# A change to a kernel

A Trainium2 kernel in raw Bass. Each change is traced through the code before it is run; then its result is given, and at the end why.

## The inputs

From the reference program:

~~~python
kernel_name = 'mk_vit_tower_cls_d4_tok_img256_r4_ffa447'
~~~

The reference program's inputs, by name, type and shape:

~~~text
x: float32 [2, 64, 128, 64]
cls_tok: float32 [1, 1, 64]
L0_tok_W: float32 [64, 1152]
L0_attn_x_mix: float32 [6, 64]
L0_attn_W_r: float32 [64, 64]
L0_attn_W_k: float32 [64, 64]
L0_attn_W_v: float32 [64, 64]
L0_attn_W_o: float32 [64, 64]
L0_attn_A_w: float32 [64, 64]
L0_attn_B_w: float32 [64, 64]
L0_attn_b_w: float32 [64]
L0_attn_A_a: float32 [64, 64]
L0_attn_B_a: float32 [64, 64]
L0_attn_b_a: float32 [64]
L0_attn_A_g: float32 [64, 128]
L0_attn_B_g: float32 [128, 64]
L0_attn_k_k: float32 [64]
L0_attn_k_a: float32 [64]
L0_attn_r_k: float32 [64]
L0_attn_gn_w: float32 [64]
L0_attn_gn_b: float32 [64]
L0_ffn_attention_mask: float32 [8, 1, 1, 1024]
L0_ffn_wr: float32 [64, 1]
L0_ffn_br: float32 [1]
L0_ffn_w1: float32 [64, 256]
L0_ffn_b1: float32 [256]
L0_ffn_w2: float32 [256, 64]
L0_ffn_b2: float32 [64]
L1_attn_Wq: float32 [64, 64]
L1_attn_bq: float32 [64]
L1_attn_Wk: float32 [64, 64]
L1_attn_bk: float32 [64]
L1_attn_Wv: float32 [64, 64]
L1_attn_bv: float32 [64]
L1_ffn_ln1_w: float32 [64]
L1_ffn_ln2_w: float32 [64]
L1_ffn_wq: float32 [64, 64]
L1_ffn_wk: float32 [32, 64]
L1_ffn_wv: float32 [32, 64]
L1_ffn_wo: float32 [64, 64]
L1_ffn_router_w: float32 [8, 64]
L1_ffn_w1: float32 [8, 170, 64]
L1_ffn_w2: float32 [8, 64, 170]
L1_ffn_w3: float32 [8, 170, 64]
L2_attn_w_qkv: float32 [192, 64]
L2_attn_w_proj: float32 [64, 64]
L2_attn_qn_w: float32 [2]
L2_attn_kn_w: float32 [2]
L2_ffn_router_w: float32 [32, 64]
L2_ffn_router_b: float32 [32]
L2_ffn_W1: float32 [32, 64, 16]
L2_ffn_b1: float32 [32, 16]
L2_ffn_W2: float32 [32, 16, 64]
L2_ffn_b2: float32 [32, 64]
L3_attn_wq: float32 [512, 65]
L3_attn_wv: float32 [512, 65]
L3_attn_wk: float32 [8, 64]
L3_attn_fanout_w: float32 [64, 65]
L3_attn_a2a: int32 [255]
L3_ffn_gate_w: float32 [64, 8]
L3_ffn_gate_b: float32 [8]
L3_ffn_w1: float32 [8, 64, 256]
L3_ffn_b1: float32 [8, 256]
L3_ffn_w2: float32 [8, 256, 64]
L3_ffn_b2: float32 [8, 64]
~~~

## The kernel

This version passes the check below. Parts that the changes do not touch are left out, as marked.

~~~python
from contextlib import ExitStack
import numpy as np
import concourse.bass as bass
from concourse import mybir
ALU = mybir.AluOpType
ACT = mybir.ActivationFunctionType
F32 = mybir.dt.float32
I32 = mybir.dt.int32
BF16 = mybir.dt.bfloat16
AX = mybir.AxisListType
B = 2
D = 64
SEQ = 1025
P = 114
NT = 9
T = B * NT
PADSEQ = P * NT
COLS = B * PADSEQ
GRP = 3 * P
NG = T // 3
# ... lines 21 to 24 left out
LEVELS = (2, 4, 8, 16, 32)
PATTERN = ("DAPDADADDPDADADA", "DAPDADAPDADADPDA", "DAPDADADDPDADADA", "DAPDADAPDADADPDA")
class Chain:
    def __init__(self, eng, sem):
        self.eng, self.sem, self.n = eng, sem, 0
    def __call__(self, ins):
        self.n += 1
        ins.then_inc(self.sem, 1)
        self.eng.wait_ge(self.sem, self.n)
def constants():
    c = {}
    ident = np.eye(128, dtype=np.float32)
# ... lines 37 to 104 left out
def bc(ap, n):
    return ap.unsqueeze(1).to_broadcast([ap.shape[0], n, ap.shape[1]])
def bcl(ap, w):
    return ap.unsqueeze(2).to_broadcast([ap.shape[0], ap.shape[1], w])
class Core:
    def __init__(self, nc, A, ctx):
        self.nc, self.A, self.ctx = nc, A, ctx
        self.ps = ctx.enter_context(nc.psum_tensor("ps", [128, 8, 512], F32))
        self.h = self.sb("h", [P, T, D])
        self.ident = self.sb("ident", [128, 128])
        self.written = nc.alloc_semaphore(name="out_written")
        self.sems = []
    def sb(self, name, shape, dt=F32, ctx=None):
        return (ctx or self.ctx).enter_context(self.nc.sbuf_tensor(name, shape, dt))
    def sem(self, name):
        self.sems.append(self.nc.alloc_semaphore(name=name))
        return self.sems[-1]
# ... lines 122 to 127 left out
def row(ap, n):
    return ap.unsqueeze(0).to_broadcast([n, ap.shape[0]])
def transposes(nc, K, src, rows, cols, done, free=None):
    for g in range(NG):
        if free is not None:
            free(g)
        for j in range(3):
            ins = nc.tensor.transpose(K.ps[0:cols, g, j * rows:(j + 1) * rows], src(3 * g + j),
                                      K.ident[0:rows, 0:rows])
        ins.then_inc(done, 1)
def pair_transposes(nc, K, x, done):
    for u in range(T // 2):
        ins = nc.tensor.transpose(K.ps[:, u // 3, (u % 3) * P:(u % 3 + 1) * P],
                                  x[:, 2 * u:2 * u + 2, :].rearrange("p a b -> p (a b)"), K.ident[0:P, 0:P])
        if u % 3 == 2:
            ins.then_inc(done, 1)
def layernorm_dve(nc, dve, link, x, out, tmp, st, var_ready, std_ready, eps=1e-5):
    w = x.shape[2]
    link(nc.vector.tensor_reduce(st[:, 0, :], x, AX.X, ALU.add))
    link(nc.vector.tensor_scalar(st[:, 0, :], st[:, 0, :], 1.0 / w, None, ALU.mult))
    link(nc.vector.tensor_tensor(out, x, bcl(st[:, 0, :], w), ALU.subtract))
    link(nc.vector.tensor_tensor(tmp, out, out, ALU.mult))
    link(nc.vector.tensor_reduce(st[:, 1, :], tmp, AX.X, ALU.add))
    nc.vector.tensor_scalar(st[:, 1, :], st[:, 1, :], 1.0 / w, eps, ALU.mult, ALU.add).then_inc(var_ready, 1)
    dve.wait_ge(std_ready, 1)
    link(nc.vector.reciprocal(st[:, 3, :], st[:, 2, :]))
    link(nc.vector.tensor_tensor(out, out, bcl(st[:, 3, :], w), ALU.mult))
def root_act(nc, act, st, var_ready, std_ready, n=1):
    act.wait_ge(var_ready, n)
    nc.scalar.activation(st[:, 2, :], st[:, 1, :], ACT.Sqrt).then_inc(std_ready, 1)
def stage_embed(nc, K, A):
    with ExitStack() as ctx:
        sb = lambda n, s: K.sb("em_" + n, s, ctx=ctx)
        sem = lambda n: K.sem("em_" + n)
# ... lines 162 to 166 left out
        XT = sb("XT", [128, COLS])
# ... lines 168 to 170 left out
        emb_ps, emb_sb, tr_ps, edge_ok = sem("emb_ps"), sem("emb_sb"), sem("tr_ps"), sem("edge_ok")
        h_ok = sem("h_ok")
        ps = K.ps
        x = A["x"]
        with nc.Block() as block:
            @block.sync
            def _(sp):
                W = A["L0_tok_W"].rearrange("(a g) (s c) -> g s a c", g=4, c=64)
# ... lines 179 to 224 left out
                def turn(g):
                    for j in range(3):
                        t = 3 * g + j
                        ins = nc.tensor.matmul(ps[0:P, g % 3, j * 64:(j + 1) * 64], XT[:, t * P:(t + 1) * P], id2[:],
                                               start=True, stop=True)
                    ins.then_inc(tr_ps, 1)
# ... lines 231 to 255 left out
        sb = lambda n, s: K.sb("rw_" + n, s, ctx=outer)
        TM = sb("TM", [P, T, 384])
        pre = dict(rows=sb("rows", [P, 5, 64]), rel=sb("rel", [P, 2, P]), sums=sb("sums", [P, 2]),
                   mask4=sb("mask4", [P, 4, P]), half=sb("half", [P, 8, 64]),
                   scaled_in=K.sem("rw_scaled_in"), chunks_in=K.sem("rw_chunks_in"))
# ... lines 261 to 274 left out
        sb = lambda n, s: K.sb("rp_" + n, s, ctx=ctx)
        sem = lambda n: K.sem("rp_" + n)
        ps, ident = K.ps, K.ident
        x2 = sb("x2", [P, T, 128])
        tmp = sb("tmp", [P, T, 64])
        st = sb("st", [P, 4, T])
        S = sb("S", [128, 2, PADSEQ + 1])
# ... lines 282 to 287 left out
        w_in, mix_in, z_ok, wmix = sem("w_in"), sem("mix_in"), sem("zeros"), sem("wmix")
        chain, var_ready, std_ready, x_ready, x_twice = (sem("chain"), sem("var"), sem("std"), sem("x"), sem("x_twice"))
        tr_ps, s_top, s_bot = sem("tr_ps"), sem("s_top"), sem("s_bottom")
# ... lines 291 to 394 left out
        sb = lambda n, s: K.sb("rs_" + n, s, ctx=ctx)
        sem = lambda n: K.sem("rs_" + n)
        ps, ident = K.ps, K.ident
        rows, rel, sums, c_in = pre["rows"], pre["rel"], pre["sums"], pre["scaled_in"]
        Bt, Kt = BK[:, :, 0], BK[:, :, 1]
        kk = sb("kk", [P, T, 64])
        tmp = sb("tmp", [P, T, 64])
# ... lines 402 to 409 left out
        st = sb("st", [P, 4, T])
        lm = sb("lm", [128, NT, 2])
        chain, achain = sem("chain"), sem("achain")
        w_bias, a_bias, gated, nsq, nroot, cum_ps = (sem("w_bias"), sem("a_bias"), sem("gated"), sem("nsq"),
                                                     sem("nroot"), sem("cum_ps"))
        e_ok, scaled, tr_ps, tr_sb, lm_ps = sem("exps"), sem("scaled"), sem("tr_ps"), sem("tr_sb"), sem("lm_ps")
# ... lines 416 to 497 left out
def rwkv_chunks(nc, K, A, TM, QT, Bt, Kt, Y, F, O, pre):
    with ExitStack() as ctx:
        sb = lambda n, s: K.sb("rc_" + n, s, ctx=ctx)
        ps, ident = K.ps, K.ident
        sem = lambda n: K.sem("rc_" + n)
        M4 = sb("M4", [P, T, 4, P])
        XF = sb("XF", [P, T, P])
        mask4, half, c_in = pre["mask4"], pre["half"], pre["chunks_in"]
        sub, eye = half[:, 6], half[:, 7]
# ... lines 507 to 509 left out
        with ExitStack() as inner:
# ... lines 511 to 517 left out
            GRPS = T // 2
# ... lines 519 to 664 left out
        eye = sb("eye", [128, 64])
        eye_ok, hf_sb = sem("eye"), sem("hf_sb")
# ... lines 667 to 767 left out
        sb = lambda n, s: K.sb("ro_" + n, s, ctx=ctx)
        sem = lambda n: K.sem("ro_" + n)
        ps = K.ps
        tmp = sb("tmp", [P, T, 64])
        on = sb("on", [P, T, 64])
        st = sb("st", [P, 4, T])
        gn = sb("gn", [P, 2, 64])
        Wo2 = sb("Wo2", [128, 128])
        OT = sb("OT", [128, 3, GRP])
        z_ok = sem("zeros")
        c_in, chain, var_ready, std_ready = sem("c_in"), sem("chain"), sem("var"), sem("std")
        o_ok, tr_ps, tr_sb, y_ps = sem("o_ok"), sem("tr_ps"), sem("tr_sb"), sem("y_ps")
# ... lines 780 to 822 left out
def stage_depths(nc, K, A):
# ... lines 824 to 826 left out
    PAIRS = T // 2
    with ExitStack() as ctx:
        sb = lambda n, s: K.sb("md_" + n, s, ctx=ctx)
        sem = lambda n: K.sem("md_" + n)
        ps = K.ps
        xn, tmp, st = sb("xn", [P, T, 64]), sb("tmp", [P, T, 64]), sb("st", [P, 4, T])
        wr = sb("wr", [P, 64])
        br = sb("br", [P, 1])
        before = sb("before", [P, P])
        w1, w2 = sb("w1", [128, 256]), sb("w2", [128, 2, 64])
        b1, b2 = sb("b1", [128, 2]), sb("b2", [128, 1])
# ... lines 838 to 843 left out
        XT = sb("XT", [128, PAIRS * P])
        HT = sb("HT", [128, 2, 2, PAIRS * P])
        YT = sb("YT", [128, PAIRS * P])
        c_in, chain, var_ready, std_ready = sem("c_in"), sem("chain"), sem("var"), sem("std")
        x_ok, w_ok, tr_ps, tr_sb, row_ps, row_sb = (sem("x_ok"), sem("w_ok"), sem("tr_ps"), sem("tr_sb"),
                                                    sem("row_ps"), sem("row_sb"))
# ... lines 850 to 992 left out
    H = 8
    with ExitStack() as ctx:
        sb = lambda n, s: K.sb("la_" + n, s, ctx=ctx)
        sem = lambda n: K.sem("la_" + n)
        ps = K.ps
        xn, tmp, st = sb("xn", [P, T, 64]), sb("tmp", [P, T, 64]), sb("st", [P, 4, T])
        Win = sb("Win", [64, 3, 64])
        WT = sb("WT", [65, 192])
        XT = sb("XT", [65, COLS])
# ... lines 1002 to 1013 left out
        D, L = sb("D", [H, 128]), sb("L", [H, 128])
# ... lines 1015 to 1020 left out
        c_in, chain, var_ready, std_ready = sem("c_in"), sem("chain"), sem("var"), sem("std")
        x_ok, wt_ps, wt_sb, tr_ps, tr_sb = sem("x_ok"), sem("wt_ps"), sem("wt_sb"), sem("tr_ps"), sem("tr_sb")
# ... lines 1023 to 1029 left out
        gr_ps, r_ok, cx_ps, cx_ok = sem("gr_ps"), sem("r_ok"), sem("cx_ps"), sem("cx_ok")
# ... lines 1031 to 1244 left out
def rms_dve(nc, dve, link, x, out, tmp, st, wrow, var_ready, std_ready, eps=1e-6):
# ... lines 1246 to 1252 left out
def stage_gqa(nc, K, A):
    with ExitStack() as ctx:
        x2 = K.sb("gq_x", [P, T, 64], ctx=ctx)
        W = ExpertWeights(K, ctx)
        gqa_attention(nc, K, A, x2, W)
        moe_top2(nc, K, A, x2, W)
class ExpertWeights:
    NE, FF = 8, 170
    HID = NE * FF
    NCH = -(-HID // 128)
    def __init__(self, K, ctx):
        self.rows = [min(128, self.HID - 128 * c) for c in range(self.NCH)]
        HID, NCH = self.HID, self.NCH
# ... lines 1266 to 1269 left out
        self.first = K.sb("ew_first", [P, 8], ctx=ctx)
# ... lines 1271 to 1274 left out
        HID, NCH = self.HID, self.NCH
        self.win = K.sb("ew_win", [128, NCH, 128], ctx=ctx)
        self.w2in = K.sb("ew_w2in", [64, HID], ctx=ctx)
        self.rin = K.sb("ew_rin", [8, 2, 64], ctx=ctx)
# ... lines 1279 to 1284 left out
PARTS = ((0, 0), (0, 1), (1, 0), (1, 1), (0, 2), (2, 0))
# ... lines 1286 to 1299 left out
        sb = lambda n, s, dt=F32: K.sb("ga_" + n, s, dt, ctx=ctx)
        sem = lambda n: K.sem("ga_" + n)
        ps = K.ps
        xh, tmp, st, st2 = sb("xh", [P, T, 64]), sb("tmp", [P, T, 64]), sb("st", [P, 4, T]), sb("st2", [P, 4, T])
# ... lines 1304 to 1659 left out
                def turn(a):
                    pe.wait_ge(y_sb, a + 1)
                    if a >= 2:
                        pe.wait_ge(y_ok, a - 1)
                    for k in range(3):
                        ins = nc.tensor.transpose(ps[0:P, 6 + a % 2, 128 * k:128 * k + 128],
                                                  Y[:, a % 2, k * P:(k + 1) * P], K.ident[:])
                    ins.then_inc(yt_ps, 1)
# ... lines 1668 to 1694 left out
def moe_top2(nc, K, A, x2, W):
    NE, HID, NCH, rows = W.NE, W.HID, W.NCH, W.rows
    KW = 64
    with ExitStack() as ctx:
# ... lines 1699 to 1721 left out
        silu_ok, hid_ok, dn_ps, dn_sb, bk_ps, bk_ok = (sem("silu_ok"), sem("hid_ok"),
                                                              sem("dn_ps"), sem("dn_sb"), sem("bk_ps"), sem("bk_ok"))
        N = NG * NCH
        with nc.Block() as block:
# ... lines 1726 to 1736 left out
            def _(dve):
# ... lines 1738 to 1777 left out
                def back(g):
                    dve.wait_ge(bk_ps, g + 1)
                    hh = K.h[:, 3 * g:3 * g + 3].rearrange("p a b -> p (a b)")
# ... lines 1781 to 1823 left out
            def _(pe):
# ... lines 1825 to 1849 left out
                def turn(g):
                    pe.wait_ge(dn_sb, g + 1)
                    if g:
                        pe.wait_ge(bk_ok, g)
                    for j in range(3):
                        ins = nc.tensor.matmul(ps[0:P, 7, 64 * j:64 * j + 64], OT[:, g % 2, j * P:(j + 1) * P],
                                               eye2[:], start=True, stop=True)
                    ins.then_inc(bk_ps, 1)
# ... lines 1858 to 1893 left out
def pairs_prepare(nc, K, A, Q12, K12, V1, qk, wpT):
    with ExitStack() as ctx:
# ... lines 1896 to 1902 left out
        XT = sb("XT", [64, COLS])
# ... lines 1904 to 1908 left out
        c_in, chain, var_ready, std_ready = sem("c_in"), sem("chain"), sem("var"), sem("std")
        x_ok, wt_ps, wt_sb, tr_ps, tr_sb, last_sb = (sem("x_ok"), sem("wt_ps"), sem("wt_sb"), sem("tr_ps"),
                                                     sem("tr_sb"), sem("last_sb"))
        qkv_ps, qkv_sb, ones_ok, zero_ok, m_ok, r_ok = (sem("qkv_ps"), sem("qkv_sb"), sem("ones"), sem("zeros"),
# ... lines 1913 to 2040 left out
def pairs_attend(nc, K, A, Q12, K12, V1, qk, Yt, YL):
    SCALE = float(np.float32(1.0 / np.sqrt(2)))
    BH = 16
# ... lines 2044 to 2048 left out
    per = len(steps)
    diag = {0: (0,), 1: (0, 384), 2: (0, 256), 7: (0,), 8: (0, 384)}
    RING = 4
    N = BH * per
    TURNS = {0: ("q", 0), 1: ("q", 1), 2: ("k", 0), 3: ("k", 1), 4: ("y", 0), 5: ("y", 1), 6: ("y", 2)}
    YTILES = ((0, 3), (3, 6), (6, 8))
# ... lines 2055 to 2071 left out
    with ExitStack() as ctx:
# ... lines 2073 to 2088 left out
        chain, ls_ok, le_ok, lw_ok = sem("chain"), sem("ls_ok"), sem("le_ok"), sem("lw_ok")
        with nc.Block() as block:
# ... lines 2091 to 2094 left out
            def _(dve):
# ... lines 2096 to 2098 left out
                def bring(bh, which, i):
                    dve.wait_ge(turn_ps, number[bh, which, i] + 1)
                    if which == "y":
                        t0, t1 = YTILES[i]
# ... lines 2103 to 2176 left out
            def _(pe):
                def turn(bh, which, i):
                    k = number[bh, which, i]
                    if k:
                        pe.wait_ge(turn_sb, k)
                    if which == "y":
                        pe.wait_ge(y_sb, 2 * bh + (2 if i else 1))
                        t0, t1 = YTILES[i]
                        for t in range(t0, t1):
                            ins = nc.tensor.transpose(ps[:, 7, (t - t0) * 128:(t - t0 + 1) * 128],
                                                      Yc[:, bh % 2, t * 128:(t + 1) * 128], K.ident[:])
                    elif which == "last":
                        pe.wait_ge(lw_ok, 2)
                        ins = nc.tensor.matmul(ps[0:1, 7, 0:192], V1[:, 0, 2:3], LW[:].rearrange("p b c -> p (b c)"),
                                               start=True, stop=True)
                    else:
                        src = Q12 if which == "q" else K12
                        for t in range(4):
                            ins = nc.tensor.transpose(
                                ps[:, 7, :].bitcast(BF16)[:, t * 128:(t + 1) * 128],
                                src[:, (bh // 8) * 8 + 4 * i + t, 4 * (bh % 8):4 * (bh % 8) + 4, :]
                                .rearrange("p h e -> p (h e)"), identb[:])
                    ins.then_inc(turn_ps, 1)
# ... lines 2200 to 2226 left out
                for n in range(N + per):
# ... lines 2228 to 2242 left out
                    if 2 <= n < N + 2:
                        attend(n - 2)
                    for t in turns_at(n):
                        turn(*t)
def pairs_project(nc, K, A, Yt, YL, wpT):
    with ExitStack() as ctx:
# ... lines 2249 to 2254 left out
        with nc.Block() as block:
# ... lines 2256 to 2277 left out
                    act.wait_ge(yt_ps, g + 1)
                    nc.scalar.copy(YT[:, g // 2, 512 * (g % 2):512 * (g % 2) + 512], ps[0:64, g, :]).then_inc(yt_sb, 1)
            @block.vector
            def _(dve):
                nc.vector.memset(YT[:, :, SEQ:PADSEQ], 0.0).then_inc(last_sb, 1)
                dve.wait_ge(last_ps, 1)
                nc.vector.tensor_copy(YT[:, :, SEQ - 1], ps[0:64, 4, 0:2]).then_inc(last_sb, 1)
                for g in range(NG):
# ... lines 2286 to 2455 stand in the diff
                def out(g):
                    act.wait_ge(dn_ps, (g + 1) * NCH)
                    act.wait_ge(bk_ok, g) if g else None
                    nc.scalar.copy(OT[:, g % 2], ps[:, 4 + g % 2, 0:GRP]).then_inc(dn_sb, 1)
                for g in range(NG):
                    for c in range(0, NCH, 2):
                        n = g * NCH + c
                        act.wait_ge(up_ps, n + 1)
                        if n >= RING:
                            act.wait_ge(dn_ps, n - RING + 1)
                        nc.scalar.activation(H[:, n % RING], ps[:, n % 4, 0:GRP], ACT.Relu).then_inc(re_act, 1)
# ... lines 2467 to 2501 stand in the diff
                    if c == 0:
                        nc.tensor.matmul(o, b2[64:XR], XT[64:XR, g * GRP:(g + 1) * GRP], start=True, stop=False)
                    nc.tensor.matmul(o, W2[:, c], H[:, n % RING], start=(c == 1), stop=(c >= NCH - 2)).then_inc(dn_ps, 1)
                def turn(g):
                    pe.wait_ge(dn_sb, g + 1)
                    if g >= 2:
                        pe.wait_ge(bk_ok, g - 1)
                    for j in range(3):
                        ins = nc.tensor.matmul(ps[0:P, 6 + g % 2, 64 * j:64 * j + 64],
                                               OT[:, g % 2, j * P:(j + 1) * P], eye2[:], start=True, stop=True)
                    ins.then_inc(bk_ps, 1)
# ... lines 2513 to 2518 stand in the diff
                                         XT[:, g * GRP:(g + 1) * GRP], start=True, stop=True).then_inc(up_ps, 1)
                    if n % 2 and n >= 3:
                        down(n - 3)
# ... lines 2522 to 2527 stand in the diff
    def __init__(self, nc, K, ctx):
        sb = lambda n, s, dt=F32: K.sb("ci_" + n, s, dt, ctx=ctx)
        E, HALF = self.E, self.HALF
        self.ROWS = E * SLOTS + T * P
        self.xbuf = nc.dram_tensor("cp_xbuf", [self.ROWS, 64], F32, kind="Internal").ap()
        self.ybuf = nc.dram_tensor("cp_ybuf", [self.ROWS, 64], F32, kind="Internal").ap()
        self.gate, self.rbias, self.first = sb("gate", [128, E]), sb("rbias", [P, E]), sb("first", [P, E])
        self.tri, self.onesP, self.rmask = sb("tri", [P, P]), sb("onesP", [P, P]), sb("rmask", [P, 1])
        self.slot, self.dump = sb("slot", [P, E]), sb("dump", [P, T])
        self.W1, self.W2 = sb("W1", [128, HALF, self.FF]), sb("W2", [128, 2 * E, 64])
        self.b1in, self.b2in = sb("b1in", [2 * E, 128]), sb("b2in", [HALF, 128])
        self.zero = sb("zero", [128, 24 * 64])
        self.cst = sb("cst", [P, 3, 192])
        self.small_in, self.weights_in, self.zero_ok, self.zeroed = (K.sem("ci_small"), K.sem("ci_weights"),
                                                                     K.sem("ci_zero"), K.sem("ci_zeroed"))
        self.filled = K.sem("ci_filled")
    def load(self, sp, A):
        E, HALF, ROWS = self.E, self.HALF, self.ROWS
        for h in range(2):
            sp.dma_start(self.gate[64 * h:64 * h + 64], A["L3_ffn_gate_w"]).then_inc(self.small_in, 16)
        sp.dma_start(self.rbias[:], row(A["L3_ffn_gate_b"], P)).then_inc(self.small_in, 16)
        sp.dma_start(self.first[:], A["c_first8"]).then_inc(self.small_in, 16)
        sp.dma_start(self.tri[:], A["c_causal"]).then_inc(self.small_in, 16)
        sp.dma_start(self.rmask[:], A["c_rowmask"]).then_inc(self.small_in, 16)
        sp.dma_start(self.slot[:], A["c_slot"]).then_inc(self.small_in, 16)
        sp.dma_start(self.dump[:], A["c_dump"]).then_inc(self.small_in, 16)
        sp.dma_start(self.b1in[:], A["L3_ffn_b1"].rearrange("e (j p) -> (e j) p", j=2)).then_inc(self.small_in, 16)
        for h in range(2):
            sp.dma_start(self.b2in[:, 64 * h:64 * h + 64], A["L3_ffn_b2"][HALF * h:HALF * h + HALF]
                         ).then_inc(self.small_in, 16)
        sp.wait_ge(self.zero_ok, 1)
        sp.dma_start(self.xbuf[0:E * SLOTS].rearrange("(p k) d -> p (k d)", p=128),
                     self.zero[:, 0:E * SLOTS // 128 * 64]).then_inc(self.zeroed, 16)
        sp.dma_start(self.ybuf[E * SLOTS:ROWS].rearrange("(p k) d -> p (k d)", p=P),
                     self.zero[0:P, 0:T * 64]).then_inc(self.zeroed, 16)
        for h in range(2):
            sp.dma_start(self.W1[64 * h:64 * h + 64], A["L3_ffn_w1"][HALF * h:HALF * h + HALF].rearrange(
                "e d f -> d e f")).then_inc(self.weights_in, 16)
        sp.dma_start(self.W2[:], A["L3_ffn_w2"].rearrange("e f d -> (e f) d").rearrange("(c p) d -> p c d", p=128)
                     ).then_inc(self.weights_in, 16)
    def fill(self, nc, pool):
        nc.gpsimd.memset(self.zero[:], 0.0).then_inc(self.zero_ok, 1)
        pool.wait_ge(self.zero_ok, 1)
        nc.gpsimd.memset(self.onesP[:], 1.0).then_inc(self.filled, 1)
        for k, v in enumerate((1e4, -1e4, 0.0)):
            pool.wait_ge(self.filled, k + 1)
            nc.gpsimd.memset(self.cst[:, k], v).then_inc(self.filled, 1)
def stage_capacity(nc, K, A, C):
# ... lines 2576 to 2578 left out
    SIX = 6
    TURNS = [slice(3 * g, 3 * g + 3) for g in range(5)] + [slice(15, 17), slice(17, 18)]
    with ExitStack() as ctx:
# ... lines 2582 to 2584 left out
        xo, tmp, st = sb("xo", [P, T, 64]), sb("tmp", [P, T, 64]), sb("st", [P, 4, T])
        bT = sb("bT", [128, 2 * E + HALF])
        XT = sb("XT", [128, T // 2 * P])
        lg, key, pos, run = sb("lg", [P, T, E]), sb("key", [P, T, E]), sb("pos", [P, T, E]), sb("run", [P, T, E])
# ... lines 2589 to 2596 left out
        mk = sb("mk", [P, 2, 192], mybir.dt.uint32)
        chain, var_ready, std_ready, x_ok = sem("chain"), sem("var"), sem("std"), sem("x_ok")
        b_ps, b_sb, tr_ps, tr_sb, lg_ps, e_ok, le_ok, key_ok, cum_ps = (
# ... lines 2600 to 2604 left out
        up_ps, re_act, re_dve, dn_ps, dn_sb, ys_ps, ys_sb, stored = (
# ... lines 2606 to 2609 left out
        with nc.Block() as block:
# ... lines 2611 to 2635 left out
            def _(dve):
# ... lines 2637 to 2731 left out
                FMAX = 3.4028234663852886e38
                for k, s in enumerate(TURNS):
                    n = 64 * (s.stop - s.start)
                    dve.wait_ge(back_in[k], 16 * (s.stop - s.start))
                    hh = K.h[:, s].rearrange("p a b -> p (a b)")
# ... lines 2737 to 2792 left out
            def _(pe):
                def turn(g):
                    pe.wait_ge(x_ok, g + 1)
                    for u in range(3 * g, 3 * g + 3):
                        ins = nc.tensor.transpose(ps[:, g, (u % 3) * P:(u % 3 + 1) * P],
                                                  xo[:, 2 * u:2 * u + 2, :].rearrange("p a b -> p (a b)"),
                                                  K.ident[0:P, 0:P])
                    ins.then_inc(tr_ps, 1)
# ... lines 2801 to 2807 left out
                def count(g):
# ... lines 2809 to 2812 left out
                    k2 = key[:, SIX * g:SIX * g + SIX].rearrange("p t e -> p (t e)")
# ... lines 2814 to 2884 left out
NSEL = 255
SELP = 256
class DistanceInputs:
    def __init__(self, K, ctx):
# ... lines 2889 to 2893 left out
        self.wq, self.wv, self.fo = sb("wq", [128, 4, 65]), sb("wv", [128, 4, 65]), sb("fo", [64, 65])
        self.WqT, self.WvT, self.fT = sb("WqT", [65, 512]), sb("WvT", [65, 512]), sb("fT", [65, 64])
# ... lines 2896 to 2900 left out
        self.in_, self.filled, self.w_ps, self.w_sb, self.selected = (K.sem("dw_in"), K.sem("dw_filled"),
                                                                      K.sem("dw_w_ps"), K.sem("dw_w_sb"),
                                                                      K.sem("dw_selected"))
    LOADS = 15
    def load(self, nc, sp, A):
        sp.dma_start(self.wq[:], A["L3_attn_wq"].rearrange("(k p) d -> p k d", p=128)).then_inc(self.in_, 16)
        sp.dma_start(self.wv[:], A["L3_attn_wv"].rearrange("(k p) d -> p k d", p=128)).then_inc(self.in_, 16)
        sp.dma_start(self.fo[:], A["L3_attn_fanout_w"]).then_inc(self.in_, 16)
        sp.dma_start(self.half[:], A["c_half"]).then_inc(self.in_, 16)
        sp.dma_start(self.ai[:], row(A["L3_attn_a2a"], P)).then_inc(self.in_, 16)
        sp.dma_start(self.ci[:, 0:1], A["L3_attn_a2a"][0:128].unsqueeze(1)).then_inc(self.in_, 16)
        sp.dma_start(self.ci[0:127, 1:2], A["L3_attn_a2a"][128:NSEL].unsqueeze(1)).then_inc(self.in_, 16)
        sp.dma_start(self.tok[:], A["c_token"]).then_inc(self.in_, 16)
        sp.dma_start(self.tokrow[:], row(A["c_tokenrow"], 128)).then_inc(self.in_, 16)
        with nc.allow_non_contiguous_dma(reason="four columns"):
            for h in range(2):
                sp.dma_start(self.wk[64 * h:64 * h + 64],
                             A["L3_attn_wk"].rearrange("(p h) c -> h c p", h=2)[h]).then_inc(self.in_, 16)
            sp.dma_start(self.wkT[:], A["L3_attn_wk"].rearrange("h c -> c h")).then_inc(self.in_, 16)
        sp.dma_start(self.sign[:], A["c_sign"]).then_inc(self.in_, 16)
        sp.dma_start(self.win[:], A["c_window"]).then_inc(self.in_, 16)
        sp.dma_start(self.own[:], A["c_own"]).then_inc(self.in_, 16)
    def fill(self, nc, pool):
        nc.gpsimd.memset(self.af[:], -1.0).then_inc(self.filled, 1)
        pool.wait_ge(self.filled, 1)
        nc.gpsimd.memset(self.cf[:], -1.0).then_inc(self.filled, 1)
        pool.wait_ge(self.filled, 2)
        nc.gpsimd.memset(self.XD[64:65], 1.0).then_inc(self.filled, 1)
        pool.wait_ge(self.filled, 3)
        nc.gpsimd.memset(self.XD[64:65, :, 3, 111:128:16], 0.0).then_inc(self.filled, 1)
        pool.wait_ge(self.filled, 4)
        pool.wait_ge(self.in_, 16 * self.LOADS)
        nc.gpsimd.tensor_copy(self.half8[:].rearrange("p (a h) -> p a h", h=2), bc(self.half[:], 4)
                              ).then_inc(self.filled, 1)
        for b in range(B):
            pool.wait_ge(self.filled, 5 + b)
            nc.gpsimd.tensor_copy(self.VR[:, b, :, :, 64], bc(self.half8[:], 4)).then_inc(self.filled, 1)
    def turn(self, nc, pe, K, ps):
# ... lines 2939 to 2968 stand in the diff
def stage_distance(nc, K, A, D, C):
    with ExitStack() as ctx:
        sb = lambda n, s, dt=F32: K.sb("ds_" + n, s, dt, ctx=ctx)
        xn = sb("xn", [P, T, 64])
        rstd = sb("rstd", [P, T])
        acc = sb("acc", [128, B, 2, 64])
        distance_attend(nc, K, A, D, xn, rstd, acc)
        distance_output(nc, K, A, xn, rstd, D, acc, C)
def distance_attend(nc, K, A, D, xn, rstd, acc):
    RING = 12
# ... lines 2979 to 2988 left out
    with ExitStack() as ctx:
# ... lines 2990 to 3000 left out
        AD = sb("AD", [128, RING, 4, SELP])
        PP = sb("PP", [128, 8, SELP])
        rec = sb("rec", [128, 2, 2])
        chain, var_ready, std_ready, gvar, gstd = sem("chain"), sem("var"), sem("std"), sem("gvar"), sem("gstd")
        g_ps, xg_ok, t_ps, x_ok, q_ps, q_sb = (sem("g_ps"), sem("xg_ok"), sem("t_ps"), sem("x_ok"), sem("q_ps"),
# ... lines 3006 to 3237 left out
def distance_output(nc, K, A, xn, rstd, D, acc, C):
    with ExitStack() as ctx:
# ... lines 3240 to 3244 left out
        s_ps, sig_ok, y_ok, tr_ps, tr_sb, o_ps, one_ok = (sem("s_ps"), sem("sig_ok"), sem("y_ok"), sem("tr_ps"),
                                                          sem("tr_sb"), sem("o_ps"), sem("one_ok"))
        x_ok = sem("x_ok")
# ... lines 3248 to 3328 left out
~~~

## The check

Each version is built for the chip and then run in the instruction-level simulator with its race detector on. The run must end, and the outputs must be finite and agree with the reference within bounds. A version can fail by a data race, a semaphore race, a deadlock, NaN or inf, wrong values, a read of memory that it has not written, or a refusal by the build. The simulator fills memory that was never written with NaN and refuses most reads of bytes that still belong to an earlier tile. The race detector takes semaphore waits and drains, with what follows from them, as order. Queue order serves between TensorE's matmuls and transposes, except in the row-tile case below; on another engine it does not order a compute instruction's write after an earlier compute instruction's read, whatever the distance. It also counts as data races, when nothing orders them, two engines on one PSUM bank and 32-partition quadrant, reads included; two matmuls from different row tiles of one tiling mode into one bank and quadrant; and two Pool instructions in which different Q7 cores both read or both write the same 16 partitions, the cores being counted from each operand's start partition. A wait on an engine's compute instruction covers its earlier compute instructions. Most reads of SBUF or PSUM bytes last written under another tensor's name are refused, padding included.

## Change 1, to the kernel above

~~~diff
--- before.py
+++ after.py
@@ -2286,170 +2286,120 @@
                     dve.wait_ge(o_ps, g + 1)
                     hh = K.h[:, 3 * g:3 * g + 3, :].rearrange("p a b -> p (a b)")
                     nc.vector.tensor_tensor(hh, ps[0:P, (5 + g) % 8, 0:192], hh, ALU.add)
-def routed(nc, K, A, pre, E, FF, names, capacity, D):
-    BIG = 1e30
+def stage_switch(nc, K, A, D):
+    E, FF, BIG = 32, 16, 1e30
     HID = E * FF
     NCH = HID // 128
-    rw, rb, w1n, b1n, w2n, b2n = names
-    XR = 96
-    RING = 8
+    XR, RING, PARTS, SIX = 96, 8, 3, 6
+    LBANK = (6, 7, 5)
+    N = NG * NCH
     with ExitStack() as ctx:
-        sb = lambda n, s, dt=F32: K.sb(pre + n, s, dt, ctx=ctx)
-        sem = lambda n: K.sem(pre + n)
+        sb = lambda n, s, dt=F32: K.sb("sw_" + n, s, dt, ctx=ctx)
+        sem = lambda n: K.sem("sw_" + n)
         ps = K.ps
         xo, tmp, st = sb("xo", [P, T, XR]), sb("tmp", [P, T, 64]), sb("st", [P, 4, T])
-        rwT = sb("rwT", [64, E])
-        rin = sb("rin", [E, 64]) if not capacity else None
-        rbias = sb("rbias", [P, E])
-        first = sb("first", [P, E])
-        W1 = sb("W1", [XR, HID])
-        W2 = sb("W2", [128, NCH, 64])
-        b2 = sb("b2", [XR, 64])
-        eye = sb("eye", [XR, E])
+        rwT, rin, rmean = sb("rwT", [64, E]), sb("rin", [E, 64]), sb("rmean", [E, 2])
+        rbias, first = sb("rbias", [P, E]), sb("first", [P, E])
+        W1, W2 = sb("W1", [XR, HID]), sb("W2", [128, NCH, 64])
+        b2, eye = sb("b2", [XR, 64]), sb("eye", [XR, E])
         XT = sb("XT", [XR, COLS])
-        lg, key = sb("lg", [P, T, E]), sb("key", [P, T, E])
-        s1 = sb("s1", [P, 4, T])
-        H = sb("H", [128, RING, GRP])
-        OT = sb("OT", [128, 2, GRP])
+        lg, key, s1 = sb("lg", [P, T, E]), sb("key", [P, T, E]), sb("s1", [P, 2, T])
+        H, OT = sb("H", [128, RING, GRP]), sb("OT", [128, 2, GRP])
         eye2 = sb("eye2", [128, 64])
-        c_in, wz_ok, chain, var_ready, std_ready = sem("c_in"), sem("wz_ok"), sem("chain"), sem("var"), sem("std")
-        x_ok, tr_ps, tr_sb, w1_ok, rw_ps, rw_sb = (sem("x_ok"), sem("tr_ps"), sem("tr_sb"), sem("w1_ok"),
+        r_in, c_in, chain, var_ready, std_ready = sem("r_in"), sem("c_in"), sem("chain"), sem("var"), sem("std")
+        r_ok, tr_ps, tr_sb, w1_ok, rw_ps, rw_sb = (sem("r_ok"), sem("tr_ps"), sem("tr_sb"), sem("w1_ok"),
                                                    sem("rw_ps"), sem("rw_sb"))
         lg_ps, one_ok, xo_ps, xo_sb, z_ok = sem("lg_ps"), sem("one_ok"), sem("xo_ps"), sem("xo_sb"), sem("zeros")
         up_ps, re_act, re_dve, dn_ps, dn_sb, bk_ps, bk_ok = (sem("up_ps"), sem("re_act"), sem("re_dve"), sem("dn_ps"),
                                                              sem("dn_sb"), sem("bk_ps"), sem("bk_ok"))
-        if capacity:
-            tri, onesP = sb("tri", [P, P]), sb("onesP", [P, P])
-            rmask, pos = sb("rmask", [P, 1]), sb("pos", [P, T, E])
-            run = sb("run", [P, T, E])
-            yy, mk, cst = sb("yy", [P, 2, 192]), sb("mk", [P, 2, 192], mybir.dt.uint32), sb("cst", [P, 3, 192])
-            e_ok, le_ok, oh_ok, cum_ps = sem("e_ok"), sem("le_ok"), sem("oh_ok"), sem("cum_ps")
-        N = NG * NCH
-        n_in = 9 if not capacity else 11
+        part = lambda p: slice(SIX * p, SIX * p + SIX)
         with nc.Block() as block:
             @block.sync
             def _(sp):
-                if capacity:
-                    sp.dma_start(rwT[:], A[rw]).then_inc(c_in, 16)
-                    sp.dma_start(tri[:], A["c_causal"]).then_inc(c_in, 16)
-                    sp.dma_start(rmask[:], A["c_rowmask"]).then_inc(c_in, 16)
-                else:
-                    sp.dma_start(rin[:], A[rw]).then_inc(c_in, 16)
-                sp.dma_start(rbias[:], row(A[rb], P)).then_inc(c_in, 16)
+                sp.dma_start(rin[:], A["L2_ffn_router_w"]).then_inc(r_in, 16)
+                sp.dma_start(rbias[:], row(A["L2_ffn_router_b"], P)).then_inc(c_in, 16)
                 sp.dma_start(first[:], A[f"c_first{E}"]).then_inc(c_in, 16)
-                sp.dma_start(W1[0:64].rearrange("d (e f) -> d e f", e=E), A[w1n].rearrange("e d f -> d e f")
-                             ).then_inc(c_in, 16)
-                sp.dma_start(W2[:], A[w2n].rearrange("e f d -> (e f) d").rearrange("(c p) d -> p c d", p=128)
-                             ).then_inc(c_in, 16)
-                D.load(nc, sp, A)
-                sp.wait_ge(z_ok, 3)
-                sp.dma_start(W1[64:64 + E], row(A[b1n].rearrange("e f -> (e f)"), E)).then_inc(c_in, 16)
-                sp.dma_start(b2[64:64 + E], A[b2n]).then_inc(c_in, 16)
+                sp.dma_start(W1[0:64].rearrange("d (e f) -> d e f", e=E),
+                             A["L2_ffn_W1"].rearrange("e d f -> d e f")).then_inc(c_in, 16)
                 sp.dma_start(eye[64:64 + E], A[f"c_eye{E}"]).then_inc(c_in, 16)
                 sp.dma_start(eye[0:E], A[f"c_eye{E}"]).then_inc(c_in, 16)
+                sp.dma_start(W1[64:64 + E], row(A["L2_ffn_b1"].rearrange("e f -> (e f)"), E)).then_inc(c_in, 16)
+                sp.dma_start(W2[:], A["L2_ffn_W2"].rearrange("e f d -> (e f) d").rearrange("(c p) d -> p c d", p=128)
+                             ).then_inc(c_in, 16)
+                sp.dma_start(b2[64:64 + E], A["L2_ffn_b2"]).then_inc(c_in, 16)
+                D.load(nc, sp, A)
             @block.gpsimd
             def _(pool):
-                nc.gpsimd.memset(xo[:, :, 64:XR], 0.0).then_inc(z_ok, 1)
-                pool.wait_ge(z_ok, 1)
-                nc.gpsimd.memset(W1[64:XR], 0.0).then_inc(z_ok, 1)
-                pool.wait_ge(z_ok, 2)
-                nc.gpsimd.memset(b2[64:XR], 0.0).then_inc(z_ok, 1)
-                pool.wait_ge(z_ok, 3)
+                link = Chain(pool, z_ok)
+                pool.wait_ge(c_in, 16 * 8)
+                w = W1[64:64 + E].rearrange("p (e f) -> p e f", e=E)
+                link(nc.gpsimd.tensor_tensor(w, w, bcl(eye[64:64 + E], FF), ALU.mult))
+                link(nc.gpsimd.tensor_scalar(eye[64:64 + E], eye[64:64 + E], -1.0, BIG, ALU.add, ALU.mult))
+                nc.gpsimd.tensor_tensor(w, w, bcl(eye[64:64 + E], FF), ALU.add).then_inc(w1_ok, 1)
+                pool.wait_ge(w1_ok, 1)
                 D.fill(nc, pool)
             @block.vector
             def _(dve):
                 link = Chain(dve, chain)
                 tt = nc.vector.tensor_tensor
+                x = xo[:, :, 0:64]
+                link(nc.vector.tensor_reduce(st[:, 0, :], K.h[:], AX.X, ALU.add))
+                link(nc.vector.tensor_scalar(st[:, 0, :], st[:, 0, :], 1.0 / 64, None, ALU.mult))
+                link(tt(x, K.h[:], bcl(st[:, 0, :], 64), ALU.subtract))
+                dve.wait_ge(r_in, 16)
+                link(nc.vector.tensor_reduce(rmean[:, 0:1], rin[:], AX.X, ALU.add))
+                link(nc.vector.tensor_scalar(rmean[:, 1:2], rmean[:, 0:1], 1.0 / 64, None, ALU.mult))
+                nc.vector.tensor_scalar(rin[:], rin[:], rmean[:, 1:2], None, ALU.subtract).then_inc(r_ok, 1)
+                link(tt(tmp[:], x, x, ALU.mult))
+                link(nc.vector.tensor_reduce(st[:, 1, :], tmp[:], AX.X, ALU.add))
+                nc.vector.tensor_scalar(st[:, 1, :], st[:, 1, :], 1.0 / 64, 1e-5, ALU.mult, ALU.add
+                                        ).then_inc(var_ready, 1)
+                dve.wait_ge(std_ready, 1)
+                link(nc.vector.reciprocal(st[:, 3, :], st[:, 2, :]))
+                def choose(p):
+                    t = part(p)
+                    l, c = lg[:, t], key[:, t]
+                    dve.wait_ge(lg_ps, p + 1)
+                    link(tt(l, ps[0:P, LBANK[p], 0:SIX * E].rearrange("p (t e) -> p t e", e=E), bcl(st[:, 3, t], E),
+                            ALU.mult))
+                    if p == 0:
+                        dve.wait_ge(c_in, 16 * 8)
+                    link(tt(l, l, bc(rbias[:], SIX), ALU.add))
+                    link(nc.vector.tensor_reduce(s1[:, 0, t], l, AX.X, ALU.max))
+                    link(tt(c, l, bcl(s1[:, 0, t], E), ALU.is_equal))
+                    link(tt(c, c, bc(first[:], SIX), ALU.mult))
+                    link(nc.vector.tensor_reduce(s1[:, 1, t], c, AX.X, ALU.max))
+                    tt(xo[:, t, 64:64 + E], c, bcl(s1[:, 1, t], E), ALU.is_equal).then_inc(one_ok, 1)
+                for p in range(PARTS):
+                    link(tt(xo[:, part(p), 0:64], xo[:, part(p), 0:64], bcl(st[:, 3, part(p)], 64), ALU.mult))
+                    choose(p)
                 link(tt(eye2[:], K.ident[:, 0:64], K.ident[:, 64:128], ALU.add))
-                layernorm_dve(nc, dve, link, K.h[:], xo[:, :, 0:64], tmp[:], st[:], var_ready, std_ready)
-                nc.vector.tensor_copy(st[:, 0, :], st[:, 3, :]).then_inc(x_ok, 1)
-                dve.wait_ge(c_in, 16 * n_in)
-                w = W1[64:64 + E].rearrange("p (e f) -> p e f", e=E)
-                link(tt(w, w, bcl(eye[64:64 + E], FF), ALU.mult))
-                link(nc.vector.tensor_scalar(eye[64:64 + E], eye[64:64 + E], -1.0, BIG, ALU.add, ALU.mult))
-                tt(w, w, bcl(eye[64:64 + E], FF), ALU.add).then_inc(w1_ok, 1)
-                dve.wait_ge(lg_ps, 1)
-                per = 512 // E
-                for k in range((T + per - 1) // per):
-                    t0, t1 = k * per, min(T, (k + 1) * per)
-                    link(tt(lg[:, t0:t1], ps[0:P, 6 + k, 0:(t1 - t0) * E].rearrange("p (t e) -> p t e", e=E),
-                            bc(rbias[:], t1 - t0), ALU.add))
-                link(nc.vector.tensor_reduce(s1[:, 0], lg[:], AX.X, ALU.max))
-                if capacity:
-                    tt(lg[:], lg[:], bcl(s1[:, 0], E), ALU.subtract).then_inc(e_ok, 1)
-                    dve.wait_ge(le_ok, 1)
-                    link(nc.vector.tensor_reduce(s1[:, 1], lg[:], AX.X, ALU.add))
-                    link(nc.vector.reciprocal(s1[:, 1], s1[:, 1]))
-                    link(tt(lg[:], lg[:], bcl(s1[:, 1], E), ALU.mult))
-                    link(nc.vector.tensor_reduce(s1[:, 0], lg[:], AX.X, ALU.max))
-                link(tt(key[:], lg[:], bcl(s1[:, 0], E), ALU.is_equal))
-                link(tt(key[:], key[:], bc(first[:], T), ALU.mult))
-                link(nc.vector.tensor_reduce(s1[:, 1], key[:], AX.X, ALU.max))
-                tt(xo[:, :, 64:64 + E], key[:], bcl(s1[:, 1], E), ALU.is_equal).then_inc(one_ok, 1)
-                D.select(nc, dve, link)
-                if capacity:
-                    link(nc.vector.memset(onesP[:], 1.0))
-                    dve.wait_ge(one_ok, 1)
-                    link(nc.vector.tensor_copy(key[:], xo[:, :, 64:64 + E]))
-                    for b in range(B):
-                        t = b * NT + NT - 1
-                        nc.vector.tensor_scalar(key[:, t], key[:, t], rmask[:, 0:1], None, ALU.mult).then_inc(oh_ok, 1)
-                    dve.wait_ge(cum_ps, 1)
-                    link(nc.vector.memset(run[:, 0], 0.0))
-                    for t in range(1, T):
-                        link(tt(run[:, t], ps[0:P, 7, E * (t - 1):E * t], run[:, t - 1], ALU.add))
-                    link(tt(pos[:], ps[0:P, 6, 0:T * E].rearrange("p (t e) -> p t e", e=E), run[:], ALU.add))
-                    link(tt(pos[:], pos[:], key[:], ALU.mult))
-                    link(nc.vector.tensor_reduce(s1[:, 2], pos[:], AX.X, ALU.add))
-                    link(nc.vector.tensor_scalar(s1[:, 2], s1[:, 2], float(capacity), None, ALU.is_le))
-                    link(tt(s1[:, 3], s1[:, 2], s1[:, 0], ALU.mult))
-                    for k, v in enumerate((1e4, -1e4, 0.0)):
-                        link(nc.vector.memset(cst[:, k], v))
                 def back(g):
                     dve.wait_ge(bk_ps, g + 1)
-                    s = slice(3 * g, 3 * g + 3)
-                    hh = K.h[:, s].rearrange("p a b -> p (a b)")
-                    if not capacity:
-                        nc.vector.scalar_tensor_tensor(hh, ps[0:P, 6 + g % 2, 0:192], 0.0, hh, ALU.max,
-                                                       ALU.add).then_inc(bk_ok, 1)
-                        return
-                    y = yy[:, g % 2]
-                    link(tt(y.rearrange("p (a b) -> p a b", a=3),
-                            ps[0:P, 6 + g % 2, 0:192].rearrange("p (a b) -> p a b", a=3), bcl(s1[:, 3, s], 64),
-                            ALU.mult))
-                    FMAX = 3.4028234663852886e38
-                    for k, (op, v) in enumerate(((ALU.is_gt, FMAX), (ALU.is_lt, -FMAX), (ALU.not_equal, None))):
-                        if v is None:
-                            link(tt(mk[:, g % 2], y, y, op))
-                        else:
-                            link(nc.vector.tensor_scalar(mk[:, g % 2], y, v, None, op))
-                        link(nc.vector.copy_predicated(y, mk[:, g % 2], cst[:, k]))
-                    tt(hh, y, hh, ALU.add).then_inc(bk_ok, 1)
+                    hh = K.h[:, 3 * g:3 * g + 3].rearrange("p a b -> p (a b)")
+                    nc.vector.scalar_tensor_tensor(hh, ps[0:P, 6 + g % 2, 0:192], 0.0, hh, ALU.max,
+                                                   ALU.add).then_inc(bk_ok, 1)
                 for g in range(NG):
-                    for c in range(NCH):
+                    for c in range(1, NCH, 2):
                         n = g * NCH + c
-                        if n % 2:
-                            dve.wait_ge(up_ps, n + 1)
-                            if n >= RING:
-                                dve.wait_ge(dn_ps, n - RING + 1)
-                            nc.vector.tensor_scalar(H[:, n % RING], ps[:, n % 4, 0:GRP], 0.0, None,
-                                                    ALU.max).then_inc(re_dve, 1)
+                        dve.wait_ge(up_ps, n + 1)
+                        if n >= RING:
+                            dve.wait_ge(dn_ps, n - RING + 1)
+                        nc.vector.tensor_scalar(H[:, n % RING], ps[:, n % 4, 0:GRP], 0.0, None,
+                                                ALU.max).then_inc(re_dve, 1)
                     if g:
                         back(g - 1)
+                    if g < NG - 1:
+                        D.select(nc, dve, link, g)
                 back(NG - 1)
             @block.scalar
             def _(act):
-                root_act(nc, act, st[:], var_ready, std_ready)
                 for g in range(NG):
                     act.wait_ge(tr_ps, g + 1)
                     nc.scalar.copy(XT[0:64, g * GRP:(g + 1) * GRP], ps[0:64, g, 0:GRP]).then_inc(tr_sb, 1)
-                if not capacity:
-                    act.wait_ge(rw_ps, 1)
-                    nc.scalar.copy(rwT[:], ps[0:64, 6, 0:E]).then_inc(rw_sb, 1)
-                else:
-                    act.wait_ge(e_ok, 1)
-                    nc.scalar.activation(lg[:], lg[:], ACT.Exp).then_inc(le_ok, 1)
-                D.evict(nc, act, ps)
+                act.wait_ge(rw_ps, 1)
+                nc.scalar.copy(rwT[:], ps[0:64, 6, 0:E]).then_inc(rw_sb, 1)
+                root_act(nc, act, st[:], var_ready, std_ready)
                 for g in range(NG):
                     act.wait_ge(xo_ps, g + 1)
                     nc.scalar.copy(XT[:, g * GRP:(g + 1) * GRP], ps[0:XR, g, 0:GRP]).then_inc(xo_sb, 1)
@@ -2467,35 +2417,32 @@
                     if g:
                         out(g - 1)
                 out(NG - 1)
+                D.evict(nc, act, ps)
             @block.tensor
             def _(pe):
-                pe.wait_ge(x_ok, 1)
-                transposes(nc, K, lambda t: xo[:, t, 0:64], P, 64, tr_ps)
-                pe.wait_ge(c_in, 16 * n_in)
-                if not capacity:
-                    nc.tensor.transpose(ps[0:64, 6, 0:E], rin[:], K.ident[0:E, 0:E]).then_inc(rw_ps, 1)
-                    pe.wait_ge(rw_sb, 1)
-                pe.wait_ge(tr_sb, NG)
-                per = 512 // E
-                for t in range(T):
-                    ins = nc.tensor.matmul(ps[0:P, 6 + t // per, (t % per) * E:(t % per + 1) * E],
-                                           XT[0:64, t * P:(t + 1) * P], rwT[:], start=True, stop=True)
-                ins.then_inc(lg_ps, 1)
-                D.turn(nc, pe, K, ps)
-                pe.wait_ge(one_ok, 1)
-                pe.wait_ge(z_ok, 3)
-                pe.wait_ge(D.w_sb, 3)
-                transposes(nc, K, lambda t: xo[:, t, :], P, XR, xo_ps)
-                if capacity:
-                    pe.wait_ge(oh_ok, 2)
-                    k2 = key[:].rearrange("p t e -> p (t e)")
-                    nc.tensor.matmul(ps[0:P, 6, 0:T * E], tri[:], k2, start=True, stop=True)
-                    nc.tensor.matmul(ps[0:P, 7, 0:T * E], onesP[:], k2, start=True, stop=True).then_inc(cum_ps, 1)
+                transposes(nc, K, lambda t: K.h[:, t], P, 64, tr_ps)
+                pe.wait_ge(r_ok, 1)
+                nc.tensor.transpose(ps[0:64, 6, 0:E], rin[:], K.ident[0:E, 0:E]).then_inc(rw_ps, 1)
+                pe.wait_ge(rw_sb, 1)
+                for p in range(PARTS):
+                    pe.wait_ge(tr_sb, NG if p == 2 else 2 * p + 2)
+                    for i in range(SIX):
+                        t = SIX * p + i
+                        ins = nc.tensor.matmul(ps[0:P, LBANK[p], i * E:(i + 1) * E], XT[0:64, t * P:(t + 1) * P], rwT[:],
+                                               start=True, stop=True)
+                    ins.then_inc(lg_ps, 1)
+                for g in range(NG):
+                    pe.wait_ge(one_ok, g // 2 + 1)
+                    for i in range(3):
+                        ins = nc.tensor.transpose(ps[0:XR, g, i * P:(i + 1) * P], xo[:, 3 * g + i, :],
+                                                  K.ident[0:P, 0:P])
+                    ins.then_inc(xo_ps, 1)
                 pe.wait_ge(w1_ok, 1)
-                pe.wait_ge(xo_sb, NG)
                 def down(n):
                     g, c = n // NCH, n % NCH
                     pe.wait_ge(re_dve if n % 2 else re_act, n // 2 + 1)
+                    if c == 0:
+                        pe.wait_ge(xo_sb, NG)
                     if c == 0 and g >= 2:
                         pe.wait_ge(dn_sb, g - 1)
                     o = ps[64 * (c % 2):64 * (c % 2) + 64, 4 + g % 2, 0:GRP]
@@ -2513,6 +2460,8 @@
                 for n in range(N + 2):
                     if n < N:
                         g, c = n // NCH, n % NCH
+                        if c == 0:
+                            pe.wait_ge(xo_sb, max(g + 1, 4))
                         if n >= 4:
                             pe.wait_ge(re_dve if n % 2 else re_act, (n - 4) // 2 + 1)
                         nc.tensor.matmul(ps[:, n % 4, 0:GRP], W1[:, c * 128:(c + 1) * 128],
@@ -2522,6 +2471,7 @@
                         down(n - 2)
                         if (n - 2) % NCH == NCH - 1 and (n - 2) // NCH:
                             turn((n - 2) // NCH - 1)
+                D.turn(nc, pe, K, ps)
                 turn(NG - 1)
 class CapacityInputs:
     E, FF, HALF, PARTS_ = 8, 256, 4, 3
@@ -2939,30 +2889,32 @@
         pe.wait_ge(self.in_, 16 * self.LOADS)
         for i, w in enumerate((self.wq, self.wv)):
             for k in range(4):
-                nc.tensor.transpose(ps[0:65, 3 + i, 128 * k:128 * k + 128], w[:, k], K.ident[:])
-        nc.tensor.transpose(ps[0:65, 5, 0:64], self.fo[:], K.ident[0:64, 0:64]).then_inc(self.w_ps, 1)
+                nc.tensor.transpose(ps[0:65, i, 128 * k:128 * k + 128], w[:, k], K.ident[:])
+        nc.tensor.transpose(ps[0:65, 2, 0:64], self.fo[:], K.ident[0:64, 0:64]).then_inc(self.w_ps, 1)
     def evict(self, nc, act, ps):
         act.wait_ge(self.w_ps, 1)
-        nc.scalar.copy(self.WqT[:], ps[0:65, 3, :]).then_inc(self.w_sb, 1)
-        nc.scalar.copy(self.WvT[:], ps[0:65, 4, :]).then_inc(self.w_sb, 1)
-        nc.scalar.copy(self.fT[:], ps[0:65, 5, 0:64]).then_inc(self.w_sb, 1)
-    def select(self, nc, dve, link):
-        dve.wait_ge(self.filled, 7)
-        dve.wait_ge(self.in_, 16 * self.LOADS)
-        link(nc.vector.tensor_copy(self.af[:, 0:NSEL], self.ai[:]))
-        link(nc.vector.tensor_copy(self.cf[:, 0:1], self.ci[:, 0:1]))
-        link(nc.vector.tensor_copy(self.cf[0:127, 1:2], self.ci[0:127, 1:2]))
-        for i in range(NT):
-            nc.vector.tensor_scalar(self.Sel[:, i], self.af[:], self.tok[:, i:i + 1], None, ALU.is_equal
-                                    ).then_inc(self.selected, 1)
-        for k in range(2):
-            nc.vector.tensor_scalar(self.SelT[:, k], self.tokrow[:], self.cf[:, k:k + 1], None, ALU.is_equal
-                                    ).then_inc(self.selected, 1)
+        nc.scalar.copy(self.WqT[:], ps[0:65, 0, :]).then_inc(self.w_sb, 1)
+        nc.scalar.copy(self.WvT[:], ps[0:65, 1, :]).then_inc(self.w_sb, 1)
+        nc.scalar.copy(self.fT[:], ps[0:65, 2, 0:64]).then_inc(self.w_sb, 1)
+    def select(self, nc, dve, link, step):
+        if step == 0:
+            dve.wait_ge(self.filled, 7)
+            dve.wait_ge(self.in_, 16 * self.LOADS)
+            link(nc.vector.tensor_copy(self.af[:, 0:NSEL], self.ai[:]))
+            link(nc.vector.tensor_copy(self.cf[:, 0:1], self.ci[:, 0:1]))
+            link(nc.vector.tensor_copy(self.cf[0:127, 1:2], self.ci[0:127, 1:2]))
+        elif step < 4:
+            for i in range(3 * step - 3, 3 * step):
+                nc.vector.tensor_scalar(self.Sel[:, i], self.af[:], self.tok[:, i:i + 1], None, ALU.is_equal
+                                        ).then_inc(self.selected, 1)
+        else:
+            for k in range(2):
+                nc.vector.tensor_scalar(self.SelT[:, k], self.tokrow[:], self.cf[:, k:k + 1], None, ALU.is_equal
+                                        ).then_inc(self.selected, 1)
 def stage_last(nc, K, A):
     with ExitStack() as ctx:
         D = DistanceInputs(K, ctx)
-        routed(nc, K, A, "sw_", 32, 16, ["L2_ffn_" + n for n in ("router_w", "router_b", "W1", "b1", "W2", "b2")],
-               None, D)
+        stage_switch(nc, K, A, D)
         C = CapacityInputs(nc, K, ctx)
         stage_distance(nc, K, A, D, C)
         stage_capacity(nc, K, A, C)
~~~

### Trace

1. Hunks in order.
- `routed` becomes `stage_switch`: E=32, FF=16, HID=512, NCH=4, N=24, NG=6, T=18. The capacity branches go. `rmean` [32,2], `r_in` and `r_ok` are new, `s1` shrinks.
- sync: the `z_ok` wait goes; `rin` counts on `r_in`, the rest on `c_in`.
- gpsimd: the three memsets go; Pool now masks `W1[64:96]` and `eye[64:96]`.
- vector: `rin` is centred, logits are scaled by rstd, the choice runs in three parts of six tiles, and `D.select` is spread over steps.
- scalar: `root_act` comes after the copies; `D.evict` comes last.
- tensor: transposes read `K.h`; logits go to banks 6, 7, 5; waits change; `D.turn` follows the loop.
- `DistanceInputs`: banks 3,4,5 become 0,1,2; `select` takes `step`.

2. Do the removed memsets leave unwritten bytes? XR is 96 and E is 32, so `xo[:, t, 64:64 + E]` covers 64..95 for all tiles over parts 0:6, 6:12, 12:18. `W1[64:96]` and `b2[64:96]` are each covered by a whole DMA. `eye[64:96]` is loaded too. Nothing in the removed region was needed as padding.

3. DMA counts. `c_in` gets rbias, first, W1 top, eye twice, W1 bias, W2, b2: 8 DMAs, 128, the value that Pool and DVE wait for. `r_in` gets one, 16. `D.load` has 9 + 3 + 3 = 15, equal to `LOADS`. PE no longer waits on `c_in`; does it read `W2` unordered? It waits `w1_ok` 1, incremented by a Pool instruction issued after `pool.wait_ge(c_in, 16 * 8)`, so all eight DMAs are ordered before the expert matmuls.

4. Pool work. Operands are SBUF, all starting at partition 64, so the cores split them alike. The multiply, the `tensor_scalar` and the add are separated by `link`; the last is waited with `w1_ok`. The Trainium skill's GPSIMD page warns that consecutive Pool instructions are no barrier between the cores; here each has a wait. Values: the own column gives b1 + 0, others 0 + (-1)(1e30). `D.fill` then counts 1,2,3,4,5,6,7, and `select` waits 7. It needs only `in_` and Pool itself, so it cannot form a cycle with DVE.

5. Algebra of the logits. Formerly xn·w + b with xn=(h-mu)*rstd. Now h·(w-mean(w)) times rstd plus b. Since (h-mu)·w equals h·(w-mean(w)) over 64 features, the values agree up to rounding. `st[:,3]` is ready by the linked reciprocal before `choose(0)`. `rmean` holds sum then sum/64, linked; `r_ok` orders the centred `rin` before the PE transpose. A near tie could flip from rounding, but nothing printed makes that larger than ordinary fp32 noise.

6. First PSUM phase. h transposes fill banks 0..5, ACT copies them to `XT[0:64]`. The rin transpose goes to bank 6, ACT copies it, and PE waits `rw_sb` before logits. Part 0 reads token tiles 0..5, groups 0 and 1, `tr_sb` 2. Part 1: tiles 6..11, `tr_sb` 4. Part 2: tiles 12..17, `tr_sb` 6, writing bank 5, whose group-5 eviction is thereby finished. Each part writes 192 columns with no accumulation, so repeated `start=True` in a bank does no harm.

7. Can the xo transposes hit a bank still being read? g=0,1 wait `one_ok` 1, g=2,3 wait 2, g=4,5 wait 3. Bank 5 is read by `choose(2)` before its `one_ok` increment, and g=5 waits for 3. While `choose(1)` reads bank 7, PE writes 0,1; while `choose(2)` reads 5, PE writes 2,3. No shared bank. ACT rewrites `XT[0:64]` only after `xo_ps`, which PE increments after all logits matmuls, so their reads are covered.

8. DVE hazards inside the parts. The unlinked last op of `choose(p)` writes `xo[:, part, 64:96]` and reads `key[:, part]` and `s1[:, 1, part]`. The next part touches disjoint slices. `xo[:, part(p), 0:64]` is scaled and linked before `one_ok`. `tmp` was read linked. In-place centring of `rin` has no later DVE reader. The squares read `x` in linked order before it is scaled. ACT's `root_act` waits `var_ready`, after copies that need PE and `r_ok`; DVE issues `r_ok` and `var_ready` before `std_ready`, so no cycle.

9. Expert loop. For n=0, PE waits `xo_sb` max(1,4)=4, so banks 0..3 are evicted. n=16 waits 5 and n=20 waits 6, enough for `XT` of groups 4 and 5. `down` at c=0 waits `xo_sb` 6 before banks 4,5. ACT issues all six xo copies before its first relu, so no wait is circular. Middle trip, n=9: up waits `re_dve` 5//2+1=3, then `down(6)` waits `re_act` 4, `down(7)` waits `re_dve` 4, then `turn(0)`. DVE has issued chunks 5 and 7 before `back(0)`; ACT has issued 4 and 6 before `out(0)`. Progress holds. `turn(0)` writes bank 6 after `one_ok` 3, so choose's read is over. `eye2` is linked before DVE's first `re_dve`, which PE waits on in `down(1)`.

10. The tail. At n=25 PE does `down(22)`, `down(23)`, `turn(4)`. Then `D.turn` writes banks 0,1,2. Are the last relu reads of 20, 21, 22 done? `down(20)` waited `re_act` 11, `down(21)` `re_dve` 11, `down(22)` `re_act` 12: yes, and bank 3 by `down(23)`. DVE meanwhile reads 6 or 7, ACT reads 5. `turn(5)` waits `dn_sb` 6, from `out(5)`, which ACT issues before `D.evict`. `out(5)` waits `bk_ok` 5, from `back(4)`, fed by `turn(4)`, already issued. ACT then evicts banks 0,1,2 while `turn(5)` writes 7. No deadlock or bank clash.

11. `select` steps for g=0..4: step 0 copies with links; steps 1,2,3 give i=0..2, 3..5, 6..8; step 4 gives two `SelT`. `selected` still totals 11. `K.h` writes in `back` follow reads ordered through `lg_ps` and links.

12. Stage boundaries. PE now reads `K.h` and writes banks at once. `pairs_project` leaves its final `K.h` add without any semaphore, so ordering between stages belongs to the block end. The waits of the distance stage on `w_sb` are left out; PE's removed `w_sb` wait had guarded the shared banks, and the new banks are covered by step 10.

13. Forecast: no fault found. The riskiest accesses are the tail's `D.turn` into banks 0..2, closed by `pe.wait_ge(re_dve if n % 2 else re_act, n // 2 + 1)` in `down`, and the bank 5 reuse, closed by `one_ok` 3. The remaining doubts are routing near ties and the block-end order.

Verdict before the run: it passes the check (chance of passing: 84 in 100).

### Result

The version passed the check. It also gave the right result on a Trainium2 chip.

## Why change 1 passed

A near version failed with a data race:

~~~text
RaceCondition: Serialization hazard (Pool instruction with Q7 core 0 writing SBUF partitions 64-79 then Pool instruction with Q7 core 4 writing SBUF partitions 64-79): the earlier instruction is Pool instruction #103 and engine Pool is only synchronized with Pool instructions through #102 when the current instruction issues; two Q7 cores both reading, or both writing, the same 16 SBUF partitions at the same time can corrupt data and hang the Pool engine (seen on trn2 hardware). Make the Pool engine wait for the earlier instruction's completion before it issues the current one.
Earlier instruction:
[cut]
~~~

From that version to this one:

~~~diff
--- before.py
+++ after.py
@@ -2288,5 +2288,5 @@
                     nc.vector.tensor_tensor(hh, ps[0:P, (5 + g) % 8, 0:192], hh, ALU.add)
 def stage_switch(nc, K, A, D):
-    E, FF, BIG = 32, 16, 1e9
+    E, FF, BIG = 32, 16, 1e30
     HID = E * FF
     NCH = HID // 128
@@ -2337,4 +2337,5 @@
                 link(nc.gpsimd.tensor_scalar(eye[64:64 + E], eye[64:64 + E], -1.0, BIG, ALU.add, ALU.mult))
                 nc.gpsimd.tensor_tensor(w, w, bcl(eye[64:64 + E], FF), ALU.add).then_inc(w1_ok, 1)
+                pool.wait_ge(w1_ok, 1)
                 D.fill(nc, pool)
             @block.vector
~~~

The easiest place to break was the seam between the new masking and `D.fill(nc, pool)`. The change moves the masking of `W1` from Vector to Pool. Its last step, `nc.gpsimd.tensor_tensor(w, w, bcl(eye[64:64 + E], FF), ALU.add)`, writes from partition 64, so Q7 core 0 writes 64-79. The fill then opens with a memset of `self.af[:]`, whose declaration is not printed. If it starts at partition 0, core 4 writes 64-79.

The near version lacked `pool.wait_ge(w1_ok, 1)`. It also had `BIG` at 1e9, a constant that changes values and orders nothing. Its message says exactly this: core 0, then core 4, on partitions 64-79, with Pool synchronised only through #102. The `link` on the `tensor_scalar` fits #102, and the added wait, on a semaphore that only the final add increments, removed the race, so #103 is the final add. The details of both instructions are cut from the message. The `.then_inc(w1_ok, 1)` was there, but Pool itself did not wait for it.

The deciding rule, from the message, is that two cores must not write the same 16 partitions without a completion wait. The GPSIMD page adds that consecutive Pool instructions are no barrier between cores. In the kernel before the change, `pool.wait_ge(z_ok, 3)` stood after the memset of `b2[64:XR]` and protected the same seam.

The trace in hindsight. The forecast was right. Step 4 decided it: "the last is waited with `w1_ok`" names the line that the near version lacked. Step 4 stops short, though: its "all starting at partition 64" holds for the three masking operations, and it never observes that the fill returns to other start partitions, which is why the wait is needed. Step 13 ranks the tail and bank 5 as riskiest and omits this seam.

The result settles, for the tested inputs, the doubt in steps 5 and 13 over routing near ties. The order between stages in step 12 leaned on left-out lines and on an assumed block end. The run reported no race there.

To carry over. When compute work moves to Pool ahead of existing Pool code, compare the start partitions on both sides of the seam and look for a wait by Pool itself on the last moved instruction; an increment meant for another engine does not order Pool's next instruction.
